# Attention stage: new per-unit schedule for stack transposes, denominators, row maxima and the shared misc PSUM bank

A Trainium2 kernel in raw Bass, reviewed for correctness before it was run.

## The reference

~~~python
import numpy as np
import jax
import jax.numpy as jnp
def _softmax(x, axis=-1):
    return jax.nn.softmax(x, axis=axis)
def _gelu(x):
    return jax.nn.gelu(x, approximate=True)
def _silu(x):
    return jax.nn.silu(x)
def _sigmoid(x):
    return jax.nn.sigmoid(x)
def _layernorm(x, axis=-1, eps=1e-05):
    m = jnp.mean(x, axis=axis, keepdims=True)
    v = jnp.var(x, axis=axis, keepdims=True)
    return (x - m) / jnp.sqrt(v + eps)
def _scatter_add(tgt, idx, src, axis=0):
    return tgt.at[idx].add(src)
def _segment_sum(src, seg, n):
    return jax.ops.segment_sum(src, seg, n)
kernel_name = 'mk_prb_d1_jaxref_r4_fc8c6e'
def setup_inputs(seed: int=0):
    np.random.seed(seed)
    _w = jnp.asarray
    def _L0_attn_setup():
        import jax, jax.numpy as jnp
        import numpy as np
        H = 16
        D_IN = 512
        D_H = D_IN // H
        key = jax.random.key(seed)
        k1, k2, k3 = jax.random.split(key, 3)
        b, L = (2, 512)
        x = jax.random.normal(k1, (b, L, D_IN), dtype=jnp.float32)
        W_qkv = jax.random.normal(k2, (3 * D_IN, D_IN), dtype=jnp.float32) * D_IN ** (-0.5)
        W_o = jax.random.normal(k3, (D_IN, D_IN), dtype=jnp.float32) * D_IN ** (-0.5)
        return {'x': x, 'W_qkv': W_qkv, 'W_o': W_o}
    _L0_attn_in = _L0_attn_setup()
    def _L0_ffn_setup():
        import jax, jax.numpy as jnp
        import numpy as np
        EPS = 1e-06
        Q_B = 128.0
        def layer_norm(x):
            mean = jnp.mean(x, axis=-1, keepdims=True)
            var = jnp.var(x, axis=-1, keepdims=True)
            return (x - mean) / jnp.sqrt(var + EPS)
        def absmax_quant(x):
            gamma = jnp.max(jnp.abs(x), axis=-1, keepdims=True)
            x_hat = jnp.clip(x * Q_B / gamma, -Q_B + EPS, Q_B - EPS)
            return x_hat * gamma / Q_B
        def ternarize_weights(w):
            gamma = jnp.mean(jnp.abs(w))
            return jnp.sign(jnp.round(w / (gamma + EPS))) * gamma
        def bitlinear(x, w):
            xn = layer_norm(x)
            x_hat = xn + jax.lax.stop_gradient(absmax_quant(xn) - xn)
            w_hat = w + jax.lax.stop_gradient(ternarize_weights(w) - w)
            return jnp.einsum('bsd,od->bso', x_hat, w_hat)
        key = jax.random.key(seed)
        k1, k2, k3 = jax.random.split(key, 3)
        B, S, D = (4, 512, 512)
        x = jax.random.normal(k1, (B, S, D), dtype=jnp.float32)
        w_fc = jax.random.normal(k2, (4 * D, D), dtype=jnp.float32) / np.sqrt(D)
        w_proj = jax.random.normal(k3, (D, 4 * D), dtype=jnp.float32) / np.sqrt(4 * D)
        return {'x': x, 'w_fc': w_fc, 'w_proj': w_proj}
    _L0_ffn_in = _L0_ffn_setup()
    _d = {'L0_attn_x': _L0_attn_in['x'], 'L0_attn_W_qkv': _L0_attn_in['W_qkv'], 'L0_attn_W_o': _L0_attn_in['W_o'], 'L0_ffn_w_fc': _L0_ffn_in['w_fc'], 'L0_ffn_w_proj': _L0_ffn_in['w_proj']}
    _x0 = _d['L0_attn_x']
    _d['L0_attn_x'] = jax.random.normal(jax.random.fold_in(jax.random.key(seed), 1), (8, 1024, 512), dtype=_x0.dtype)
    del _x0
    return _d
def reference(L0_attn_x, L0_attn_W_qkv, L0_attn_W_o, L0_ffn_w_fc, L0_ffn_w_proj):
    def _L0_attn_ref(x, W_qkv, W_o):
        import jax, jax.numpy as jnp
        import numpy as np
        H = 16
        D_IN = 512
        D_H = D_IN // H
        b, L, _ = x.shape
        qkv = jnp.einsum('bld,ed->ble', x, W_qkv)
        qkv = qkv.reshape(b, 3, H, L, D_H)
        Q, K, V = (qkv[:, 0], qkv[:, 1], qkv[:, 2])
        scores = jnp.einsum('bhqd,bhkd->bhqk', Q, K) * D_H ** (-0.5)
        attn = jax.nn.softmax(scores, axis=-1)
        out = jnp.einsum('bhqk,bhkd->bhqd', attn, V)
        out = out.transpose(0, 2, 1, 3).reshape(b, L, D_IN)
        return jnp.einsum('bld,ed->ble', out, W_o)
    def _L0_ffn_ref(x, w_fc, w_proj):
        import jax, jax.numpy as jnp
        import numpy as np
        EPS = 1e-06
        Q_B = 128.0
        def layer_norm(x):
            mean = jnp.mean(x, axis=-1, keepdims=True)
            var = jnp.var(x, axis=-1, keepdims=True)
            return (x - mean) / jnp.sqrt(var + EPS)
        def absmax_quant(x):
            gamma = jnp.max(jnp.abs(x), axis=-1, keepdims=True)
            x_hat = jnp.clip(x * Q_B / gamma, -Q_B + EPS, Q_B - EPS)
            return x_hat * gamma / Q_B
        def ternarize_weights(w):
            gamma = jnp.mean(jnp.abs(w))
            return jnp.sign(jnp.round(w / (gamma + EPS))) * gamma
        def bitlinear(x, w):
            xn = layer_norm(x)
            x_hat = xn + jax.lax.stop_gradient(absmax_quant(xn) - xn)
            w_hat = w + jax.lax.stop_gradient(ternarize_weights(w) - w)
            return jnp.einsum('bsd,od->bso', x_hat, w_hat)
        h = bitlinear(x, w_fc)
        h = jax.nn.gelu(h, approximate=False)
        return bitlinear(h, w_proj)
    x = L0_attn_x
    xn = _layernorm(x, axis=-1)
    x = x + _L0_attn_ref(xn, L0_attn_W_qkv, L0_attn_W_o) + _L0_ffn_ref(xn, L0_ffn_w_fc, L0_ffn_w_proj)
    return x
_drawn_inputs = setup_inputs
def setup_inputs(seed=0):
    import zlib
    import numpy as np
    out = dict(_drawn_inputs(seed))
    spreads = {}
    factors = {}
    for name, (base, spread) in spreads.items():
        noise = np.random.default_rng([zlib.crc32(name.encode()), seed]).standard_normal(out[name].shape)
        drawn = base * np.exp(spread * noise) if base else spread * noise
        out[name] = jnp.asarray(drawn.astype(out[name].dtype))
    for name, factor in factors.items():
        out[name] = (out[name] * factor).astype(out[name].dtype)
    return out
~~~

## The kernel before

This version passed the check below.

Parts that the change does not touch are left out, as marked.

~~~python
from contextlib import ExitStack
import concourse.bass as bass
from concourse import mybir
F32 = mybir.dt.float32
F32R = mybir.dt.float32r
F16 = mybir.dt.float16
ALU = mybir.AluOpType
ACT = mybir.ActivationFunctionType
AX = mybir.AxisListType
P = 128
B, L, D = 8, 1024, 512
H, DH = 16, 32
F = 4 * D
E3 = 3 * D
CD = D // P
CF = F // P
EPS_LN = 1e-5
EPS_BIT = 1e-6
TOP = 1024.0
BANK = 512
TT = 512
STEPS = B * L // TT
UNITS1 = CF // 2
THIRDS = E3 // BANK
HG = 4
GROUPS = B * H // HG
KT_N = L // P
UNITS = 2 * KT_N
STACK = 3 * DH
AUG = STACK + 2
HEAD = L * DH
POOLED = 6
def lin(g, k, c=0):
# ... lines 34 to 36 left out
    return r * (a * k) + (o * k + c)
def shift(g, d):
    return g + d if isinstance(g, int) else (g[0], g[1], g[2] + d)
def wait(eng, sem, value):
    if not isinstance(value, int) or value > 0:
        eng.wait_ge(sem, value)
def weight_stage(nc, W_qkv, W_o, w_fc, w_proj, keep):
    n_w = F * D
    with ExitStack() as ctx:
        sb = lambda name, shape, dt=F32: ctx.enter_context(nc.sbuf_tensor(name, shape, dt))
        sem = lambda name: ctx.enter_context(nc.semaphore(name))
# ... lines 48 to 59 left out
        ps = ctx.enter_context(nc.psum_tensor("weight_psum", [P, 4, BANK], F32))
        ps16 = ctx.enter_context(nc.psum_tensor("weight_psum16", [P, 3, 2 * BANK], F16))
        psw = ctx.enter_context(nc.psum_tensor("colsum_psum", [P, BANK], F32))
# ... lines 63 to 69 left out
        S = keep["scal"]
# ... lines 71 to 139 left out
        def _(pe):
# ... lines 141 to 158 left out
            for f in range(CF):
                unit16(16 + f, [t2[:, r, f * P:(f + 1) * P] for r in range(4)])
            pe.wait_ge(free32, len(u32))
            pe.wait_ge(ld["o"], 16)
            for c in range(CD):
# ... lines 164 to 184 left out
def token_stage(nc, x, qkv_dram, yx_dram, keep):
# ... lines 186 to 188 left out
    with ExitStack() as ctx:
        sb = lambda name, shape, dt=F32: ctx.enter_context(nc.sbuf_tensor(name, shape, dt))
        sem = lambda name: ctx.enter_context(nc.semaphore(name))
# ... lines 192 to 208 left out
        psA = ctx.enter_context(nc.psum_tensor("psA", [P, 4, BANK], F32))
        psB = ctx.enter_context(nc.psum_tensor("psB", [P, 2, BANK], F32))
        psC = ctx.enter_context(nc.psum_tensor("psC", [P, 2, BANK], F32))
# ... lines 212 to 222 left out
        S = keep["scal"]
        block = ctx.enter_context(nc.Block())
        last_adds = UNITS1 - 1
        PS = 9
        VS = 6
        def steps(eng, body):
            body(0, 0, True)
            body(1, 1, True)
# ... lines 231 to 240 left out
        def _(sp):
            sp.dma_start(xs[:, 0], x_v[0]).then_inc(x_loaded[0], 16)
            def body(t, s, has_next):
                if has_next:
                    nxt = shift(t, 1)
                    wait(sp, y_stored[1 - s], turn(nxt, 16))
                    sp.dma_start(xs[:, 1 - s], x_v[at(nxt)]).then_inc(x_loaded[1 - s], 16)
                for i in range(4):
                    sp.wait_ge(b_out, lin(t, 12, 3 * i + 3))
                    sp.dma_start(qkv_v[at(t)][:, i, :], qkv[:, i % 2, :]).then_inc(qkv_stored[i % 2], 16)
                sp.wait_ge(y_ready, lin(t, 4, 4))
                sp.dma_start(yx_v[at(t)], xs[:, s]).then_inc(y_stored[s], 16)
            steps(sp, body)
            for k in range(2):
                sp.wait_ge(y_stored[k], 16 * STEPS // 2)
                sp.wait_ge(qkv_stored[k], 16 * STEPS * 2)
        @block.gpsimd
        def _(pool):
# ... lines 259 to 276 left out
            def body(t, s, has_next):
                if has_next:
                    norm(shift(t, 1), 1 - s)
                for j in range(1, UNITS1):
                    pool.wait_ge(g_ready, lin(t, UNITS1, j + 1))
                    if j == 1:
                        wait(pool, st_full, lin(t, 1))
                    else:
                        pool.wait_ge(g_added, lin(t, last_adds, j - 1))
                    nc.gpsimd.tensor_tensor(gacc[:], g[:, 0, :] if j == 1 else gacc[:], g[:, j % 4, :],
                                            ALU.add).then_inc(g_added, 1)
                pool.wait_ge(var_ready, lin(t, 1, 1))
                nc.gpsimd.tensor_tensor(st[:, 5, :], st[:, 4, :], keep["powers"][:, 0:4], ALU.pow).then_inc(rs_ready, 1)
            norm(0, 0)
            steps(pool, body)
        @block.vector
        def _(dve):
# ... lines 294 to 316 left out
            def add_square(t, j):
                dve.wait_ge(sq_ready, lin(t, UNITS1, j + 1))
                if j == 1:
                    wait(dve, st_full, lin(t, 1))
                else:
                    dve.wait_ge(sq_added, lin(t, last_adds, j - 1))
                nc.vector.tensor_tensor(sqacc[:], sq[:, 0, :] if j == 1 else sqacc[:], sq[:, j % 2, :],
                                        ALU.add).then_inc(sq_added, 1)
            def body(t, s, has_next):
                if has_next:
                    stats(shift(t, 1), 1 - s)
                wait(dve, y_full, lin(t, 4))
                for j in range(UNITS1):
                    dve.wait_ge(g_ready, lin(t, UNITS1, j + 1))
                    pair = slice(2 * j, 2 * j + 2)
                    gj = g[:, j % 4, :].rearrange("p (a b) -> p a b", a=2)
                    nc.vector.tensor_scalar(hh[:, pair, :], gj, S["inv1"], None, ALU.mult).then_inc(hh_ready, 1)
                    if j >= 2:
                        add_square(t, j - 1)
                    dve.wait_ge(hh_ready, lin(t, UNITS1, j + 1))
                    nc.vector.scalar_tensor_tensor(hl[:, pair, :], gj, S["inv1"], hh[:, pair, :],
                                                   ALU.mult, ALU.subtract).then_inc(hl_ready, 1)
                    if j == 4 and has_next:
                        normed(shift(t, 1), 1 - s)
                add_square(t, UNITS1 - 1)
                if has_next:
                    low(shift(t, 1), 1 - s)
                k = [0]
                def link(ins):
# ... lines 346 to 349 left out
                nc.vector.tensor_scalar(st[:, 0:2, :], psC[:, (s + 4) % 2, 0:8].rearrange("p (a b) -> p a b", a=2),
                                        1.0 / F, None, ALU.mult).then_inc(st_out, 1)
                dve.wait_ge(st_out, lin(t, 1, 1))
                mean, ms, var, var_eps, rs, rv, ratio = (st[:, j, :] for j in (0, 1, 2, 4, 5, 3, 6))
                link(nc.vector.tensor_tensor(var, mean, mean, ALU.mult))
                link(nc.vector.tensor_tensor(var, ms, var, ALU.subtract))
                link(nc.vector.tensor_scalar(var, var, 0.0, None, ALU.max))
                nc.vector.tensor_scalar(var_eps, var, EPS_BIT, None, ALU.add).then_inc(var_ready, 1)
                link(nc.vector.reciprocal(rv, var))
                nc.vector.tensor_scalar(mean, mean, S["ninv1"], None, ALU.mult)
                link(nc.vector.tensor_tensor(ratio, var, rv, ALU.mult))
                dve.wait_ge(rs_ready, lin(t, 1, 1))
                link(nc.vector.scalar_tensor_tensor(st[:, 7, :], rs, S["gamma12"], ratio, ALU.mult, ALU.mult))
                for i in range(4):
                    dve.wait_ge(y_full, lin(t, 4, i + 1))
                    if i:
                        dve.wait_ge(y_ready, lin(t, 4, i))
                    else:
                        wait(dve, y_ready, lin(t, 4))
                    nc.vector.scalar_tensor_tensor(cen[:], keep["colsum"][:], st[:, 0, i:i + 1],
# ... lines 370 to 375 left out
            low(0, 0)
            steps(dve, body)
        @block.scalar
        def _(act):
# ... lines 380 to 383 left out
            def square(t, j):
                act.wait_ge(g_ready, lin(t, UNITS1, j + 1))
                if j >= 2:
                    act.wait_ge(sq_added, lin(t, last_adds, max(j - 2, 1)))
                else:
                    wait(act, sq_added, lin(t, last_adds))
                nc.scalar.activation(sq[:, j % 2, :], g[:, j % 4, :], ACT.Square).then_inc(sq_ready, 1)
            def body(t, s, has_next):
                for j in range(UNITS1):
                    act.wait_ge(a_full, lin(t, UNITS1, j + 1))
                    if j >= 4:
                        act.wait_ge(hl_ready, lin(t, UNITS1, j - 3))
                        act.wait_ge(g_added, lin(t, last_adds, max(j - 4, 1)))
                    else:
                        wait(act, hl_ready, lin(t, UNITS1, j - 3))
                        wait(act, g_added, lin(t, last_adds, j - 3))
# ... lines 400 to 404 left out
                for u in range(12):
                    i, third = divmod(u, THIRDS)
                    if u == 6 and has_next:
                        high(shift(t, 1), 1 - s)
                    act.wait_ge(b_full, lin(t, 12, u + 1))
                    if third == 0:
# ... lines 411 to 414 left out
            high(0, 0)
            steps(act, body)
        @block.tensor
        def _(pe):
            def transposes(t, s, first=False):
                pe.wait_ge(x2_ready, lin(t, 1, 1))
                for c in range(CD):
                    if c >= 2:
                        pe.wait_ge(xl_ready, lin(t, 4, c - 1))
                    elif not first:
                        wait(pe, cen_ready, lin(t, 4, c - 5))
                    for i in range(4):
# ... lines 427 to 429 left out
            def body(t, s, has_next):
                pe.wait_ge(xl_ready, lin(t, 4, 4))
                for j in range(UNITS1):
                    wait(pe, g_ready, lin(t, UNITS1, j - 1))
                    for b in range(2):
                        f = 2 * j + b
                        for c in range(CD):
                            w = keep["t1T"][:, c, f * P:(f + 1) * P]
                            for k, xx in enumerate((xh, xl)):
                                last = nc.tensor.matmul(psA[:, 2 * (j % 2) + b, :], w, xx[:, s, c, :],
                                                        start=(c == 0 and k == 0), stop=(c == CD - 1 and k == 1))
                    last.then_inc(a_full, 1)
                for u in range(12):
                    i, third = divmod(u, THIRDS)
                    if u == 6 and has_next:
                        transposes(shift(t, 1), 1 - s)
                    wait(pe, b_out, lin(t, 12, u - 1))
                    cols = slice(third * BANK, (third + 1) * BANK)
                    terms = [(xx, ww, c) for c in range(CD) for xx, ww in ((xh, "wh"), (xh, "wl"), (xl, "wh"))]
                    for k, (xx, ww, c) in enumerate(terms):
                        last = nc.tensor.matmul(psB[:, u % 2, :], xx[:, s, c, i * P:(i + 1) * P], keep[ww][:, c, cols],
                                                start=(k == 0), stop=(k == len(terms) - 1))
                    last.then_inc(b_full, 1)
                pe.wait_ge(g_added, lin(t, last_adds, last_adds))
                pe.wait_ge(sq_added, lin(t, last_adds, last_adds))
                if has_next:
                    pe.wait_ge(xl_ready, lin(t, 4, 8))
                else:
                    pe.wait_ge(cen_ready, lin(t, 4))
                for q, acc in enumerate((gacc, sqacc)):
                    for i in range(4):
                        for b in range(2):
                            last = nc.tensor.matmul(psC[:, (s + 4) % 2, 4 * q + i:4 * q + i + 1],
                                                    acc[:, b * BANK + i * P:b * BANK + (i + 1) * P],
                                                    keep["ones32"][:, 0:1], start=(b == 0), stop=(b == 1))
                last.then_inc(st_full, 1)
                pe.wait_ge(hl_ready, lin(t, UNITS1, UNITS1))
                for i in range(4):
                    if i == 1:
                        pe.wait_ge(st_out, lin(t, 1, 1))
                    elif i >= 2:
                        pe.wait_ge(cen_ready, lin(t, 4, i - 1))
                    for f in range(CF):
                        for k, h in enumerate((hh, hl)):
                            last = nc.tensor.matmul(psC[:, (s + 5 + i) % 2, :], h[:, f, i * P:(i + 1) * P],
                                                    keep["t2T"][:, f, :], start=(f == 0 and k == 0),
                                                    stop=(f == CF - 1 and k == 1))
                    last.then_inc(y_full, 1)
            transposes(0, 0, first=True)
            steps(pe, body)
DEN_STEPS = KT_N - POOLED + 1
MISC = {0: {0: ("D", 1, 1), 3: ("T", 0, 0), 4: ("T", 0, 1), 5: ("T", 0, 2)}, 1: {0: ("T", 0, 3)},
        2: {0: ("T", 1, 0), 1: ("T", 1, 1)}, 3: {0: ("T", 1, 2), 1: ("T", 1, 3)},
        5: {0: ("T", 2, 0), 1: ("T", 2, 1), 3: ("A", 0)}, 6: {0: ("T", 2, 2), 1: ("T", 2, 3)},
        7: {0: ("T", 3, 0), 1: ("T", 3, 1)}, 8: {0: ("T", 3, 2), 1: ("T", 3, 3), 3: ("A", 1)},
        10: {0: ("D", 0, 0)}, 11: {3: ("A", 2)}, 14: {3: ("A", 3)}}
MAXIMA = [0] + [5] * 12 + [4] + [0] * 2
BUILD = {1: (1, 2), 4: (1, 3), 8: (2, 0), 10: (2, 1)}
INVERT = {0: (1, 1, (0, 1)), 1: (1, 1, (2,)), 2: (1, 1, (3,)),
          13: (0, 0, (0,)), 14: (0, 0, (1, 2)), 15: (0, 0, (3,))}
def attention_stage(nc, qkv_dram, ot_dram, keep):
    per_head = 2 * KT_N
    scale = DH ** -0.5
    blocks = qkv_dram.rearrange("t e -> (t e)").rearrange("(m h p x) -> m p h x", h=HG, p=P, x=HEAD // P)
    with ExitStack() as ctx:
        sb = lambda name, shape, dt=F32: ctx.enter_context(nc.sbuf_tensor(name, shape, dt))
        sem = lambda name: ctx.enter_context(nc.semaphore(name))
        qn = sb("q_rows", [P, HG, KT_N, DH])
        kn = sb("k_rows", [P, HG, KT_N, DH])
        v = sb("v_rows", [P, 2, HG, KT_N, DH])
        qs = sb("q_stack", [P, 2, KT_N, 3, DH])
        ks = sb("k_stack", [P, 2, KT_N, 3, DH])
        qT = sb("q_stackT", [P, 2, HG, L], F32R)
        kT = sb("k_stackT", [P, 2, HG, L], F32R)
        pr = sb("probs", [P, 8, HG, BANK])
        acc = sb("probs_sum", [P, 2, HG, BANK])
        oraw = sb("out_raw", [P, 2, BANK])
        den = sb("denominators", [P, BANK])
        rden = sb("inverse_denominators", [P, 2, BANK])
        on = sb("out_normed", [P, 2, BANK])
        mx = sb("half_maxima", [P, HG, KT_N, 2])
        nm = sb("negated_maxima", [P, 2, KT_N])
        au = sb("maxima_parts", [P, 2, 2, KT_N])
        rows = sb("maxima_rows", [2 * KT_N, 2, P])
        psX = ctx.enter_context(nc.psum_tensor("scores_for_maxima", [P, 2, BANK], F32))
        psS = ctx.enter_context(nc.psum_tensor("scores", [P, 2, 2, BANK], F32))
        psO = ctx.enter_context(nc.psum_tensor("outputs", [P, BANK], F32))
        psM = ctx.enter_context(nc.psum_tensor("misc", [P, BANK], F32))
        qk_loaded, v_loaded = sem("qk_loaded"), [sem("v_loaded0"), sem("v_loaded1")]
        ones_set = sem("ones_set")
        hi_ready, lo_ready = sem("hi_ready"), sem("lo_ready")
        t_full, t_out = sem("stacks_transposed"), sem("stacksT_ready")
        x_full, max_done, aug_step = sem("max_scores_full"), sem("max_done"), sem("maxima_step")
        a_full, rows_ready = sem("maxima_transposed"), sem("maxima_rows_ready")
# ... lines 524 to 530 left out
        def slot(g):
            return g % 2 if isinstance(g, int) else g[2] % 2
        def turn(g, k):
            return k * (g // 2) if isinstance(g, int) else g[0] * k + (g[2] // 2) * k
        def at(g):
            return g if isinstance(g, int) else g[0] * g[1] + g[2]
        def groups(eng, body):
            body(-1, False, True)
            body(0, True, True)
            with eng.Fori(0, (GROUPS - 4) // 2) as m:
                body((m, 2, 1), True, True)
                body((m, 2, 2), True, True)
            body(GROUPS - 3, True, True)
            body(GROUPS - 2, True, True)
            body(GROUPS - 1, True, False)
        def builds(g, w, nxt):
            ahead, h = BUILD.get(w, (0, 0))
            last = isinstance(g, int) and g + ahead >= GROUPS
            return (shift(g, ahead), h) if ahead and nxt and not last else None
        def has_half(g, cur, back):
            return cur and not (back and isinstance(g, int) and g == 0)
        def misc(g, w, cur, nxt):
            return {k: e for k, e in MISC.get(w, {}).items()
                    if (nxt if e[0] != "D" else has_half(g, cur, e[1]))}
        def freed(g, e):
            if e[0] == "T":
                return t_out, lin(shift(g, 1), 4 * HG, 4 * e[1] + e[2] + 1)
            if e[0] == "A":
                return rows_ready, lin(shift(g, 1), HG, e[1] + 1)
            return d_out, lin(shift(g, -e[1]), 2, e[2] + 1)
        @block.sync
        def _(sp):
            def load_block(dst, g, section):
                group = at(g)
                return sp.dma_start(dst.rearrange("p h i d -> p h (i d)"), blocks[group + (group // 4) * 8 + 4 * section])
            def load_qk(g):
                wait(sp, lo_ready, lin(g, 2 * HG))
                load_block(qn[:], g, 0).then_inc(qk_loaded, 16)
                load_block(kn[:], g, 1).then_inc(qk_loaded, 16)
            def load_maxima(g, h):
                sp.wait_ge(rows_ready, lin(g, HG, h + 1))
                sp.dma_start(qT[STACK:AUG, slot(g), h, :].bitcast(F32).rearrange("a (i c) -> a i c", c=P),
                             rows[:, h % 2, :]).then_inc(aug_loaded[h], 16)
            def store_ot(g, hf):
                sp.wait_ge(on_ready, lin(g, 2, hf + 1))
                sp.dma_start(ot_dram[at(g)][hf], on[:, hf, :]).then_inc(ot_stored[hf], 16)
            def body(g, cur, nxt):
                n = shift(g, 1)
                if nxt:
                    wait(sp, pv_done, lin(g, UNITS))
                    load_block(v[:, slot(n)], n, 2).then_inc(v_loaded[slot(n)], 16)
                for w in range(UNITS):
                    for e in misc(g, w, cur, nxt).values():
                        if e[0] == "A":
                            load_maxima(n, e[1])
                    for back, hf, quarters in [INVERT[w]] if w in INVERT else []:
                        if quarters[-1] == 3 and has_half(g, cur, back):
                            store_ot(shift(g, -back), hf)
                    if w == 5 and nxt and not (isinstance(g, int) and g == GROUPS - 2):
                        load_qk(shift(g, 2))
            load_qk(0)
            groups(sp, body)
            store_ot(GROUPS - 1, 1)
            for hf in range(2):
                sp.wait_ge(ot_stored[hf], 16 * GROUPS)
        @block.gpsimd
        def _(pool):
            def build(g, h):
                for k, (src, dst, hi, lo) in enumerate(((kn, ks, 0, 1), (qn, qs, 0, 2))):
                    pool.wait_ge(hi_ready, lin(g, 2 * HG, 2 * h + k + 1))
                    nc.gpsimd.tensor_tensor(dst[:, h % 2].bitcast(F32R)[:, :, lo, :], src[:, h], dst[:, h % 2, :, hi, :],
                                            ALU.subtract).then_inc(lo_ready, 1)
            def add(g, hf, j):
# ... lines 604 to 606 left out
                if j > 1:
                    pool.wait_ge(added, lin(g, 2 * (POOLED - 1), (POOLED - 1) * hf + j - 1))
                nc.gpsimd.tensor_tensor(acc[:, hf], pr[:, 0] if j == 1 else acc[:, hf], pr[:, j],
                                        ALU.add).then_inc(added, 1)
            def normalise(g, hf):
# ... lines 612 to 614 left out
                nc.gpsimd.tensor_tensor(on[:, hf, :], oraw[:, hf, :], rden[:, hf, :], ALU.mult).then_inc(on_ready, 1)
            def body(g, cur, nxt):
                for w in range(UNITS):
                    if cur and 1 <= w % 8 < POOLED:
                        add(g, w // 8, w % 8)
                    if builds(g, w, nxt):
                        build(*builds(g, w, nxt))
                    for back, hf, quarters in [INVERT[w]] if w in INVERT else []:
                        if quarters[-1] == 3 and has_half(g, cur, back):
                            normalise(shift(g, -back), hf)
            build(0, 0)
            build(0, 1)
            groups(pool, body)
            normalise(GROUPS - 1, 1)
        @block.scalar
        def _(act):
            def build(g, h):
                act.wait_ge(qk_loaded, lin(g, 32, 32))
                wait(act, t_full, lin(g, 4 * HG, 4 * h - 4))
                for src, dst, step in ((kn, ks, 2), (qn, qs, 1)):
                    hi = dst[:, h % 2].bitcast(F32R)[:, :, 0:step + 1:step, :]
                    nc.scalar.copy(hi, src[:, h].unsqueeze(2).to_broadcast([P, KT_N, 2, DH])).then_inc(hi_ready, 1)
            def exp(g, w, hp):
                act.wait_ge(s_full, lin(g, 2 * UNITS, 2 * w + hp + 1))
                if hp == 0:
                    j, q = w % 8, w // 8 - 1
                    wait(act, pv_done, lin(g, UNITS, w - 7))
                    if j < POOLED:
                        wait(act, added, lin(g, 2 * (POOLED - 1), (POOLED - 1) * q + max(j, 1)))
                    else:
                        wait(act, d_full, lin(g, 2, q + 1))
                nc.scalar.activation(pr[:, w % 8, 2 * hp:2 * hp + 2, :], psS[:, hp], ACT.Exp,
                                     scale=scale).then_inc(exp_done, 1)
            def evacuate(g, h, q):
                act.wait_ge(t_full, lin(g, 4 * HG, 4 * h + q + 1))
                dst = (kT, qT)[q // 2]
                nc.scalar.copy(dst[0:STACK, slot(g), h, (q % 2) * BANK:(q % 2 + 1) * BANK],
                               psM[0:STACK, :]).then_inc(t_out, 1)
            def out_raw(g, hf):
                act.wait_ge(pv_done, lin(g, UNITS, 8 * hf + 8))
                wait(act, on_ready, lin(g, 2, hf - 1))
                nc.scalar.copy(oraw[:, hf, :], psO[:]).then_inc(oraw_out, 1)
            def denominators(g, hf):
                act.wait_ge(d_full, lin(g, 2, hf + 1))
                wait(act, inverted, lin(g, 8, 4 * hf))
                nc.scalar.copy(den[:], psM[:]).then_inc(d_out, 1)
            def body(g, cur, nxt):
                n = shift(g, 1)
                for w in range(UNITS):
                    entries = misc(g, w, cur, nxt)
                    if cur:
                        exp(g, w, 0)
                    if 0 in entries and entries[0][0] == "T":
                        evacuate(n, entries[0][1], entries[0][2])
                    if cur:
                        exp(g, w, 1)
                    for k, e in entries.items():
                        if e[0] == "T" and k:
                            evacuate(n, e[1], e[2])
                        elif e[0] == "D":
                            denominators(shift(g, -e[1]), e[2])
                    if builds(g, w, nxt):
                        build(*builds(g, w, nxt))
                    if cur and w == 0 and not (isinstance(g, int) and g == 0):
                        out_raw(shift(g, -1), 1)
                    if cur and w == 8:
                        out_raw(g, 0)
            build(0, 0)
            build(0, 1)
            groups(act, body)
            out_raw(GROUPS - 1, 1)
            denominators(GROUPS - 1, 1)
        @block.vector
        def _(dve):
            def maximum(g, r):
                dve.wait_ge(x_full, lin(g, per_head * HG, r + 1))
                h, t, kh = r // per_head, r % per_head // 2, r % 2
                nc.vector.tensor_reduce(mx[:, h, t, kh:kh + 1], psX[:, r % 2, :], axis=AX.X, op=ALU.max).then_inc(max_done, 1)
            def split_maxima(g, h):
                dve.wait_ge(max_done, lin(g, per_head * HG, per_head * (h + 1)))
                wait(dve, a_full, lin(g, HG, h - 1))
                nc.vector.tensor_reduce(nm[:, h % 2, :], mx[:, h], axis=AX.X, op=ALU.max, negate=True).then_inc(aug_step, 1)
                dve.wait_ge(aug_step, lin(g, 3 * HG, 3 * h + 1))
                nc.vector.tensor_copy(au[:, h % 2, 0, :].bitcast(F32R), nm[:, h % 2, :]).then_inc(aug_step, 1)
                dve.wait_ge(aug_step, lin(g, 3 * HG, 3 * h + 2))
                nc.vector.tensor_tensor(au[:, h % 2, 1, :].bitcast(F32R), nm[:, h % 2, :], au[:, h % 2, 0, :],
                                        ALU.subtract).then_inc(aug_step, 1)
            def copy_rows(g, h):
                dve.wait_ge(a_full, lin(g, HG, h + 1))
                wait(dve, aug_loaded[h % 2 + 2 * (1 - h // 2)], lin(g, 16, 16 * (h // 2)))
                nc.vector.tensor_copy(rows[:, h % 2, :], psM[0:2 * KT_N, 0:P]).then_inc(rows_ready, 1)
            def invert(g, hf, quarters):
                if quarters[0] == 0:
                    dve.wait_ge(d_out, lin(g, 2, hf + 1))
                    wait(dve, on_ready, lin(g, 2, hf - 1))
                for q in quarters:
                    cols = slice(q * P, (q + 1) * P)
                    nc.vector.reciprocal(rden[:, hf, cols], den[:, cols]).then_inc(inverted, 1)
            def body(g, cur, nxt):
                n = shift(g, 1)
                r = 0
                for w in range(UNITS):
                    for k in range(MAXIMA[w] if nxt else 0):
                        maximum(n, r)
                        r += 1
                        if r % per_head == 0:
                            split_maxima(n, r // per_head - 1)
                    for e in misc(g, w, cur, nxt).values():
                        if e[0] == "A":
                            copy_rows(n, e[1])
                    for back, hf, quarters in [INVERT[w]] if w in INVERT else []:
                        if has_half(g, cur, back):
                            invert(shift(g, -back), hf, quarters)
            nc.vector.memset(kT[STACK:AUG, :, :, :].bitcast(F32), 1.0).then_inc(ones_set, 1)
            groups(dve, body)
            invert(GROUPS - 1, 1, range(4))
        @block.tensor
        def _(pe):
            def scores(g, w, hp):
                hf, i = divmod(w, KT_N)
                wait(pe, exp_done, lin(g, 2 * UNITS, 2 * w + hp - 1))
                if w == 0:
                    if hp == 0:
                        pe.wait_ge(t_out, lin(g, 4 * HG, 4 * HG))
                    for h in (2 * hp, 2 * hp + 1):
                        pe.wait_ge(aug_loaded[h], lin(g, 16, 16))
                for k in range(2):
                    h = 2 * hp + k
                    last = nc.tensor.matmul(psS[:, hp, k, :], kT[0:AUG, slot(g), h, i * P:(i + 1) * P],
                                            qT[0:AUG, slot(g), h, hf * BANK:(hf + 1) * BANK], start=True, stop=True)
                last.then_inc(s_full, 1)
            def outputs(g, w, pair):
                hf, i = divmod(w, KT_N)
                if pair == 0:
                    pe.wait_ge(exp_done, lin(g, 2 * UNITS, 2 * w + 2))
                    if w == 0:
                        pe.wait_ge(v_loaded[slot(g)], turn(g, 16) + 16)
                    if i == 0:
                        wait(pe, oraw_out, lin(g, 2, hf))
                for h in (2 * pair, 2 * pair + 1):
                    last = nc.tensor.matmul(psO[32 * h:32 * h + 32, :], v[:, slot(g), h, i, :], pr[:, w % 8, h, :],
                                            start=(i == 0), stop=(i == KT_N - 1))
                if pair == 1:
                    last.then_inc(pv_done, 1)
            def max_scores(g, r):
                h, t, kh = r // per_head, r % per_head // 2, r % 2
                if r % per_head == 0:
                    pe.wait_ge(t_out, lin(g, 4 * HG, 4 * h + 4))
                wait(pe, max_done, lin(g, per_head * HG, r - 1))
                nc.tensor.matmul(psX[:, r % 2, :], qT[0:STACK, slot(g), h, t * P:(t + 1) * P],
                                 kT[0:STACK, slot(g), h, kh * BANK:(kh + 1) * BANK], start=True, stop=True).then_inc(x_full, 1)
            def transposes(g, h, q):
                pe.wait_ge(lo_ready, lin(g, 2 * HG, 2 * h + q // 2 + 1))
                src = (ks, qs)[q // 2][:, h % 2].rearrange("p i r d -> p i (r d)")
                for k in range(4):
                    last = nc.tensor.transpose(psM[0:STACK, k * P:(k + 1) * P], src[:, 4 * (q % 2) + k, :], keep["id32"][:])
                last.then_inc(t_full, 1)
            def maxima_rows(g, h):
                pe.wait_ge(aug_step, lin(g, 3 * HG, 3 * h + 3))
                nc.tensor.transpose(psM[0:2 * KT_N, 0:P], au[:, h % 2].rearrange("p a i -> p (a i)"),
                                    keep["id32"][:]).then_inc(a_full, 1)
            def denominators(g, hf, k):
                if k == 0:
                    pe.wait_ge(exp_done, lin(g, 2 * UNITS, UNITS * (hf + 1)))
                part = pr[:, POOLED + k] if k < DEN_STEPS - 1 else acc[:, hf]
                if k == DEN_STEPS - 1:
                    pe.wait_ge(added, lin(g, 2 * (POOLED - 1), (POOLED - 1) * (hf + 1)))
                for h in range(HG):
                    last = nc.tensor.matmul(psM[32 * h:32 * h + 32, :], keep["ones32"][:, 0:32], part[:, h, :],
                                            start=(k == 0), stop=(k == DEN_STEPS - 1))
                if k == DEN_STEPS - 1:
                    last.then_inc(d_full, 1)
            def entry(g, e, before):
                if before:
                    wait(pe, *before)
                if e[0] == "T":
                    transposes(shift(g, 1), e[1], e[2])
                elif e[0] == "A":
                    maxima_rows(shift(g, 1), e[1])
                else:
                    denominators(shift(g, -e[1]), e[2], 0)
                return freed(g, e)
            def body(g, cur, nxt):
                n = shift(g, 1)
                first = isinstance(g, int) and g == 0
                before = None if isinstance(g, int) and g < 0 else freed(shift(g, -1), ("A", 3))
                for w in range(UNITS):
                    entries = misc(g, w, cur, nxt)
                    prev = (g, w - 1) if w else (shift(g, -1), UNITS - 1)
                    begin, todo = sum(MAXIMA[:w]), MAXIMA[w] if nxt else 0
                    for k in range(6):
                        if cur and k < 2:
                            scores(g, w, k)
                        if cur and 2 <= k < 4 and (w or not first):
                            outputs(*prev, k - 2)
                        if k in entries:
                            before = entry(g, entries[k], before)
                        elif 0 in entries and entries[0][0] == "D" and k < DEN_STEPS:
                            denominators(shift(g, -entries[0][1]), entries[0][2], k)
                        for r in range(begin + todo * k // 4, begin + min(todo * (k + 1) // 4, todo)):
                            max_scores(n, r)
            pe.wait_ge(ones_set, 1)
            groups(pe, body)
            for pair in range(2):
                outputs(GROUPS - 1, UNITS - 1, pair)
            wait(pe, *freed(GROUPS - 1, ("D", 0, 0)))
            for k in range(DEN_STEPS):
                denominators(GROUPS - 1, 1, k)
def output_stage(nc, ot_dram, yx_dram, out, keep):
    ot_v = ot_dram.rearrange("(b g) f p q -> b f p g q", g=HG)
    yx_v = yx_dram.rearrange("(b p f i) d -> b f p i d", p=P, f=2, i=4)
    out_v = out.rearrange("b (p f i) d -> b f p i d", p=P, f=2, i=4)
    with ExitStack() as ctx:
        sb = lambda name, shape, dt=F32: ctx.enter_context(nc.sbuf_tensor(name, shape, dt))
        sem = lambda name: ctx.enter_context(nc.semaphore(name))
        ot = sb("attention_out", [P, 2, HG, BANK])
        y = sb("x_plus_ffn", [P, 2, 4, D])
        ps = ctx.enter_context(nc.psum_tensor("projected", [P, 4, BANK], F32))
        loaded = [sem("ot_loaded0"), sem("ot_loaded1")]
        y_loaded = [sem("y_loaded0"), sem("y_loaded1")]
        stored = [sem("out_stored0"), sem("out_stored1")]
# ... lines 836 to 878 left out
def build(nc, x, W_qkv, W_o, w_fc, w_proj, out):
    qkv_dram = nc.dram_tensor("qkv_scratch", (B * L, E3), F32).ap()
    yx_dram = nc.dram_tensor("x_plus_ffn_scratch", (B * L, D), F32).ap()
    ot_dram = nc.dram_tensor("attention_scratch", (GROUPS, 2, P, BANK), F32).ap()
    with ExitStack() as ctx:
        sb = lambda name, shape, dt=F32: ctx.enter_context(nc.sbuf_tensor(name, shape, dt))
# ... lines 885 to 889 left out
        names = ("scale", "unscale", "gamma1", "gamma2", "inv1", "ninv1", "gamma12")
        keep["scal"] = {k: scalars[:, j:j + 1] for j, k in enumerate(names)}
        with ExitStack() as weights:
            wsb = lambda name, shape, dt: weights.enter_context(nc.sbuf_tensor(name, shape, dt))
# ... lines 894 to 902 left out
_INS = ["L0_attn_x", "L0_attn_W_qkv", "L0_attn_W_o", "L0_ffn_w_fc", "L0_ffn_w_proj"]
def kernel(**inputs):
# ... lines 905 to 909 left out
    for name in _INS:
        a = np.ascontiguousarray(inputs[name])
        arrays[f"in_{name}"] = a
        args.append(nc.dram_tensor(f"in_{name}", a.shape, mybir.dt.from_np(a.dtype), kind="ExternalInput").ap())
    out = nc.dram_tensor("out_0", (B, L, D), F32, kind="ExternalOutput").ap()
    build(nc, *args, out)
    r = run_bass_kernel_spmd(nc, [arrays], core_ids=[0])
    return r.results[0]["out_0"]
~~~

## The change

The attention stage interleaves score, output, transpose, maxima and denominator work on TensorE, with one PSUM bank `psM` shared by the transposes, maxima rows and denominators. The change spreads that work over eight sub-steps per unit, pulls the first two transposes of a group into the last unit of the group two earlier, and splits the three denominator steps into separate entries. Row-maxima matmuls start in unit 0 and wait only for the half of the q stack they read. The aim is to keep TensorE fed while ScalarE evacuates `psM`.

~~~diff
--- before.py
+++ after.py
@@ -477,16 +477,18 @@
                     last.then_inc(y_full, 1)
             transposes(0, 0, first=True)
             steps(pe, body)
 DEN_STEPS = KT_N - POOLED + 1
-MISC = {0: {0: ("D", 1, 1), 3: ("T", 0, 0), 4: ("T", 0, 1), 5: ("T", 0, 2)}, 1: {0: ("T", 0, 3)},
-        2: {0: ("T", 1, 0), 1: ("T", 1, 1)}, 3: {0: ("T", 1, 2), 1: ("T", 1, 3)},
-        5: {0: ("T", 2, 0), 1: ("T", 2, 1), 3: ("A", 0)}, 6: {0: ("T", 2, 2), 1: ("T", 2, 3)},
-        7: {0: ("T", 3, 0), 1: ("T", 3, 1)}, 8: {0: ("T", 3, 2), 1: ("T", 3, 3), 3: ("A", 1)},
-        10: {0: ("D", 0, 0)}, 11: {3: ("A", 2)}, 14: {3: ("A", 3)}}
-MAXIMA = [0] + [5] * 12 + [4] + [0] * 2
+MISC = {0: {3: ("T", 1, 0, 2), 7: ("T", 1, 0, 3)}, 1: {3: ("T", 1, 1, 0), 7: ("T", 1, 1, 1)},
+        2: {1: ("D", 1, 1, 0), 3: ("D", 1, 1, 1), 5: ("D", 1, 1, 2)},
+        3: {3: ("T", 1, 1, 2), 7: ("T", 1, 1, 3)}, 4: {5: ("A", 0)},
+        5: {3: ("T", 1, 2, 0), 7: ("T", 1, 2, 1)}, 6: {3: ("T", 1, 2, 2), 7: ("T", 1, 2, 3)},
+        7: {3: ("T", 1, 3, 0)}, 8: {3: ("T", 1, 3, 1), 7: ("A", 1)}, 9: {3: ("T", 1, 3, 2), 7: ("T", 1, 3, 3)},
+        10: {1: ("D", 0, 0, 0), 3: ("D", 0, 0, 1), 5: ("D", 0, 0, 2)}, 11: {3: ("A", 2)}, 14: {1: ("A", 3)},
+        15: {3: ("T", 2, 0, 0), 7: ("T", 2, 0, 1)}}
+MAXIMA = [3, 5] + [4] * 4 + [5] * 8 + [0] * 2
 BUILD = {1: (1, 2), 4: (1, 3), 8: (2, 0), 10: (2, 1)}
-INVERT = {0: (1, 1, (0, 1)), 1: (1, 1, (2,)), 2: (1, 1, (3,)),
+INVERT = {3: (1, 1, (0,)), 4: (1, 1, (1,)), 5: (1, 1, (2,)), 6: (1, 1, (3,)),
           13: (0, 0, (0,)), 14: (0, 0, (1, 2)), 15: (0, 0, (3,))}
 def attention_stage(nc, qkv_dram, ot_dram, keep):
     per_head = 2 * KT_N
     scale = DH ** -0.5
@@ -549,13 +551,16 @@
             return (shift(g, ahead), h) if ahead and nxt and not last else None
         def has_half(g, cur, back):
             return cur and not (back and isinstance(g, int) and g == 0)
         def misc(g, w, cur, nxt):
-            return {k: e for k, e in MISC.get(w, {}).items()
-                    if (nxt if e[0] != "D" else has_half(g, cur, e[1]))}
+            def has(e):
+                if e[0] == "D":
+                    return has_half(g, cur, e[1])
+                return nxt and not (e[0] == "T" and isinstance(g, int) and g + e[1] >= GROUPS)
+            return {k: e for k, e in MISC.get(w, {}).items() if has(e)}
         def freed(g, e):
             if e[0] == "T":
-                return t_out, lin(shift(g, 1), 4 * HG, 4 * e[1] + e[2] + 1)
+                return t_out, lin(shift(g, e[1]), 4 * HG, 4 * e[2] + e[3] + 1)
             if e[0] == "A":
                 return rows_ready, lin(shift(g, 1), HG, e[1] + 1)
             return d_out, lin(shift(g, -e[1]), 2, e[2] + 1)
         @block.sync
@@ -658,30 +663,30 @@
                 act.wait_ge(d_full, lin(g, 2, hf + 1))
                 wait(act, inverted, lin(g, 8, 4 * hf))
                 nc.scalar.copy(den[:], psM[:]).then_inc(d_out, 1)
             def body(g, cur, nxt):
-                n = shift(g, 1)
                 for w in range(UNITS):
                     entries = misc(g, w, cur, nxt)
                     if cur:
                         exp(g, w, 0)
-                    if 0 in entries and entries[0][0] == "T":
-                        evacuate(n, entries[0][1], entries[0][2])
+                    if 3 in entries and entries[3][0] == "T":
+                        evacuate(shift(g, entries[3][1]), *entries[3][2:])
                     if cur:
                         exp(g, w, 1)
-                    for k, e in entries.items():
-                        if e[0] == "T" and k:
-                            evacuate(n, e[1], e[2])
-                        elif e[0] == "D":
-                            denominators(shift(g, -e[1]), e[2])
+                    if 7 in entries and entries[7][0] == "T":
+                        evacuate(shift(g, entries[7][1]), *entries[7][2:])
+                    if 5 in entries and entries[5][0] == "D":
+                        denominators(shift(g, -entries[5][1]), entries[5][2])
                     if builds(g, w, nxt):
                         build(*builds(g, w, nxt))
                     if cur and w == 0 and not (isinstance(g, int) and g == 0):
                         out_raw(shift(g, -1), 1)
                     if cur and w == 8:
                         out_raw(g, 0)
             build(0, 0)
             build(0, 1)
+            for q in range(2):
+                evacuate(0, 0, q)
             groups(act, body)
             out_raw(GROUPS - 1, 1)
             denominators(GROUPS - 1, 1)
         @block.vector
@@ -757,10 +762,10 @@
                 if pair == 1:
                     last.then_inc(pv_done, 1)
             def max_scores(g, r):
                 h, t, kh = r // per_head, r % per_head // 2, r % 2
-                if r % per_head == 0:
-                    pe.wait_ge(t_out, lin(g, 4 * HG, 4 * h + 4))
+                if r % KT_N == 0:
+                    pe.wait_ge(t_out, lin(g, 4 * HG, 4 * h + 3 + t // 4))
                 wait(pe, max_done, lin(g, per_head * HG, r - 1))
                 nc.tensor.matmul(psX[:, r % 2, :], qT[0:STACK, slot(g), h, t * P:(t + 1) * P],
                                  kT[0:STACK, slot(g), h, kh * BANK:(kh + 1) * BANK], start=True, stop=True).then_inc(x_full, 1)
             def transposes(g, h, q):
@@ -784,37 +789,42 @@
                                             start=(k == 0), stop=(k == DEN_STEPS - 1))
                 if k == DEN_STEPS - 1:
                     last.then_inc(d_full, 1)
             def entry(g, e, before):
-                if before:
+                if before and not (e[0] == "D" and e[3]):
                     wait(pe, *before)
                 if e[0] == "T":
-                    transposes(shift(g, 1), e[1], e[2])
+                    transposes(shift(g, e[1]), *e[2:])
                 elif e[0] == "A":
                     maxima_rows(shift(g, 1), e[1])
                 else:
-                    denominators(shift(g, -e[1]), e[2], 0)
+                    denominators(shift(g, -e[1]), *e[2:])
                 return freed(g, e)
             def body(g, cur, nxt):
                 n = shift(g, 1)
                 first = isinstance(g, int) and g == 0
-                before = None if isinstance(g, int) and g < 0 else freed(shift(g, -1), ("A", 3))
+                before = freed(shift(g, -1), ("T", 2, 0, 1) if nxt else ("A", 3))
                 for w in range(UNITS):
                     entries = misc(g, w, cur, nxt)
                     prev = (g, w - 1) if w else (shift(g, -1), UNITS - 1)
+                    own = {0: cur, 2: cur, 4: cur and (w or not first), 6: cur and (w or not first)}
+                    steps = [k for k in range(8) if own.get(k) or k in entries]
                     begin, todo = sum(MAXIMA[:w]), MAXIMA[w] if nxt else 0
-                    for k in range(6):
-                        if cur and k < 2:
-                            scores(g, w, k)
-                        if cur and 2 <= k < 4 and (w or not first):
-                            outputs(*prev, k - 2)
+                    for a, k in enumerate(steps):
                         if k in entries:
                             before = entry(g, entries[k], before)
-                        elif 0 in entries and entries[0][0] == "D" and k < DEN_STEPS:
-                            denominators(shift(g, -entries[0][1]), entries[0][2], k)
-                        for r in range(begin + todo * k // 4, begin + min(todo * (k + 1) // 4, todo)):
+                        elif k < 4:
+                            scores(g, w, k // 2)
+                        else:
+                            outputs(*prev, k // 2 - 2)
+                        for r in range(begin + todo * a // len(steps), begin + todo * (a + 1) // len(steps)):
                             max_scores(n, r)
+                    for r in range(begin, begin + todo if not steps else begin):
+                        max_scores(n, r)
             pe.wait_ge(ones_set, 1)
+            transposes(0, 0, 0)
+            pe.wait_ge(t_out, 1)
+            transposes(0, 0, 1)
             groups(pe, body)
             for pair in range(2):
                 outputs(GROUPS - 1, UNITS - 1, pair)
             wait(pe, *freed(GROUPS - 1, ("D", 0, 0)))
~~~

## The check

The check is the build for the chip, then a run in the instruction-level simulator with its race detector on. The run must end, and the outputs must be finite and agree with the reference within bounds. The ways it can end:

A. it passes
B. a data race: two accesses to the same memory (SBUF, PSUM or DRAM) that nothing orders, a PSUM bank conflict among them
C. a semaphore race: a wait that different increments can meet, or an increment or clear that is not ordered with a wait and can change what the wait sees
D. deadlock or hang: instructions wait on each other for ever, whether the build finds the cycle, the simulator stops, or the run times out
E. NaN or inf turns up in an output or on the way
F. wrong values: finite, but they differ from the reference by more than the check allows
G. a read of memory that was never written or still holds another tile's data, or an access out of bounds
H. the build refuses the kernel: no space, an operand or instruction that the hardware rules do not allow, or a check of the builder such as low-precision accumulation
I. the chip stops the program with an error

## The review, before the run

Constants: KT_N = 8, UNITS = 16, HG = 4, GROUPS = 32, DEN_STEPS = 3. `MAXIMA` sums to 8 + 16 + 40 = 64 = 16·4, so every maximum is issued once.

**Transpose counts.** Each group makes 16 increments of `t_full` and `t_out`. Two come early, from the prologue or from `15: {3: ("T", 2, 0, 0), 7: ("T", 2, 0, 1)}`. The other fourteen come from units 0–9 of the next body. Group 30 drops the early pair through `g + e[1] >= GROUPS`, and the last body starts from `("A", 3)`. These counts match.

**psM ownership.** `before` chains each user to its predecessor's evacuation. For g = -1 it is `t_out >= 2`, which the prologue provides. Denominator steps 1 and 2 skip the wait, and no transpose falls between them. Safe.

**Early writes to kT.** In unit 15, `evacuate` writes `kT[..., slot(g+2), 0, ...]`, the slot that `scores` of group g reads. ScalarE runs `exp(g, 15, 0)` first. That waits for the last scores on heads 0 and 1, and only head 0 is overwritten. Safe.

**Stacks.** `build(g+1, 2)` needs head 0 transposed (unit 0), and `build(g+1, 3)` needs head 1 (unit 3). `build(g+2, 0)` and `build(g+2, 1)` need heads 2 and 3 (units 6 and 9). All are issued earlier.

**Denominators.** `pr` slots 6 and 7 are rewritten in units 6, 7, 14 and 15 behind `d_full`, which units 2 and 10 raise. `den` is guarded by `inverted`, and the inversions in units 3–6 and 13–15 follow. Safe.

**Maxima rows.** A(0) to A(3) need 16, 32, 48 and 64 maxima. The totals before units 4, 8, 11 and 14 are 16, 34, 49 and 64. Safe.

**Wait in max_scores.** `4 * h + 3 + t // 4` is the right dependency: both kT halves plus one qT half. What remains is whether TensorE issues those transposes before the wait.
- r = 8 (unit 2) needs T(0,3) from unit 0. Safe.
- r = 16 (unit 4) needs T(1,2) from unit 3. Safe.
- r = 32 (unit 7) needs T(2,2) from unit 6. Safe.
- r = 48 falls in unit 10 and needs T(3,2) from unit 9. Safe.
- r = 0 falls in unit 0 and needs T(0,2), which is issued in that same unit. This needs the exact step order.

In body(-1), `cur` is false, so unit 0 has `steps = [3, 7]`. T(0,2) comes first, then r = 0. This works.

In body(0), `first` removes the outputs, so `steps = [0, 2, 3, 7]` and todo = 3. After a = 0 the range is 0 to 3·1//4 = 0. After a = 1 (k = 2, the second scores) it is 0 to 3·2//4 = 1, so `max_scores(1, 0)` is emitted there. The transpose `("T", 1, 0, 2)` sits at k = 3, which is a = 2, one step later.

`max_scores(1, 0)` executes `pe.wait_ge(t_out, ...)` for 16 + 3 = 19. The increments available are 2 (prologue) + 14 + 2 (body -1) = 18. The nineteenth is ScalarE's evacuation of T(1,0,2). ScalarE waits for `t_full >= 19`, which only that transpose raises, and TensorE has it queued behind its own wait. Matmuls and waits on TensorE stay in program order; the Trainium skill's TensorE page allows only weight loads to be pulled ahead. Nothing else increments `t_out`.

Later bodies have the same order: `steps = [0, 2, 3, 4, 6, 7]`, and 3·2//6 = 1 again places r = 0 before k = 3.

No earlier failure shows. The prologue and body(-1) trace through cleanly, shapes and operands are unchanged, and tuple unpacking of the two- and four-field entries is consistent. The place that deserves the least trust is the division of `MAXIMA[0] = 3` over `steps` in unit 0.

A 3%, B 2%, C 1%, D 91%, E 0%, F 1%, G 1%, H 1%, I 0%.
Forecast: D.

## The result

The version deadlocked.

~~~text
DeadlockException: Deadlock detected!
simulate(): machine quiescent with 27 timeline(s) still parked — deadlock:
  core 0 I-5599: parked on SemWait { wait: SyncWait { sync_type: semaphore, id: 162, ant_name: Some("maxima_rows_ready"), wait_mode: sem_ge_imm, wait_value: Some(5), wait_reg: None }, receive_overhead_ns: 0 }
  core 0 I-5836: parked on SemWait { wait: SyncWait { sync_type: semaphore, id: 168, ant_name: Some("exp_done"), wait_mode: sem_ge_imm, wait_value: Some(4), wait_reg: None }, receive_overhead_ns: 35 }
  core 0 I-5838: parked on DeviceAcquire { device: Engine { engine: Pool, component: WAIT_STAGE }, role: OTHER, parts: DeviceParts { mask: 65535, mode: 0 } }
  core 0 I-5840: parked on DeviceAcquire { device: Engine { engine: Pool, component: WAIT_STAGE }, role: OTHER, parts: DeviceParts { mask: 65535, mode: 0 } }
  core 0 I-5842: parked on DeviceAcquire { device: Engine { engine: Pool, component: WAIT_STAGE }, role: OTHER, parts: DeviceParts { mask: 65535, mode: 0 } }
  core 0 I-6338: parked on SemWait { wait: SyncWait { sync_type: semaphore, id: 156, ant_name: Some("stacks_transposed"), wait_mode: sem_ge_imm, wait_value: Some(19), wait_reg: None }, receive_overhead_ns: 8 }
  core 0 I-6340: parked on DeviceAcquire { device: Engine { engine: Activation, component: WAIT_STAGE }, role: OTHER, parts: DeviceParts { mask: 65535, mode: 0 } }
  core 0 I-6342: parked on DeviceAcquire { device: Engine { engine: Activation, component: WAIT_STAGE }, role: OTHER, parts: DeviceParts { mask: 65535, mode: 0 } }
  core 0 I-6344: parked on DeviceAcquire { device: Engine { engine: Activation, component: WAIT_STAGE }, role: OTHER, parts: DeviceParts { mask: 65535, mode: 0 } }
  core 0 I-6346: parked on DeviceAcquire { device: Engine { engine: Activation, component: WAIT_STAGE }, role: OTHER, parts: DeviceParts { mask: 65535, mode: 0 } }
  core 0 I-6348: parked on DeviceAcquire { device: Engine { engine: Activation, component: WAIT_STAGE }, role: OTHER, parts: DeviceParts { mask: 65535, mode: 0 } }
  core 0 I-6350: parked on DeviceAcquire { device: Engine { engine: Activation, component: WAIT_STAGE }, role: OTHER, parts: DeviceParts { mask: 65535, mode: 0 } }
  core 0 I-6352: parked on DeviceAcquire { device: Engine { engine: Activation, component: WAIT_STAGE }, role: OTHER, parts: DeviceParts { mask: 65535, mode: 0 } }
  core 0 I-7684: parked on SemWait { wait: SyncWait { sync_type: semaphore, id: 158, ant_name: Some("max_scores_full"), wait_mode: sem_ge_imm, wait_value: Some(65), wait_reg: None }, receive_overhead_ns: 7 }
[cut]
~~~

## The repair

A later version passed the same check. Against the failing version:

~~~diff
--- before.py
+++ after.py
@@ -472,19 +472,19 @@
                     for f in range(CF):
                         for k, h in enumerate((hh, hl)):
                             last = nc.tensor.matmul(psC[:, (s + 5 + i) % 2, :], h[:, f, i * P:(i + 1) * P],
                                                     keep["t2T"][:, f, :], start=(f == 0 and k == 0),
                                                     stop=(f == CF - 1 and k == 1))
                     last.then_inc(y_full, 1)
             transposes(0, 0, first=True)
             steps(pe, body)
 DEN_STEPS = KT_N - POOLED + 1
-MISC = {0: {3: ("T", 1, 0, 2), 7: ("T", 1, 0, 3)}, 1: {3: ("T", 1, 1, 0), 7: ("T", 1, 1, 1)},
+MISC = {0: {1: ("T", 1, 0, 2), 7: ("T", 1, 0, 3)}, 1: {3: ("T", 1, 1, 0), 7: ("T", 1, 1, 1)},
         2: {1: ("D", 1, 1, 0), 3: ("D", 1, 1, 1), 5: ("D", 1, 1, 2)},
         3: {3: ("T", 1, 1, 2), 7: ("T", 1, 1, 3)}, 4: {5: ("A", 0)},
         5: {3: ("T", 1, 2, 0), 7: ("T", 1, 2, 1)}, 6: {3: ("T", 1, 2, 2), 7: ("T", 1, 2, 3)},
         7: {3: ("T", 1, 3, 0)}, 8: {3: ("T", 1, 3, 1), 7: ("A", 1)}, 9: {3: ("T", 1, 3, 2), 7: ("T", 1, 3, 3)},
         10: {1: ("D", 0, 0, 0), 3: ("D", 0, 0, 1), 5: ("D", 0, 0, 2)}, 11: {3: ("A", 2)}, 14: {1: ("A", 3)},
         15: {3: ("T", 2, 0, 0), 7: ("T", 2, 0, 1)}}
 MAXIMA = [3, 5] + [4] * 4 + [5] * 8 + [0] * 2
 BUILD = {1: (1, 2), 4: (1, 3), 8: (2, 0), 10: (2, 1)}
 INVERT = {3: (1, 1, (0,)), 4: (1, 1, (1,)), 5: (1, 1, (2,)), 6: (1, 1, (3,)),
@@ -662,20 +662,21 @@
             def denominators(g, hf):
                 act.wait_ge(d_full, lin(g, 2, hf + 1))
                 wait(act, inverted, lin(g, 8, 4 * hf))
                 nc.scalar.copy(den[:], psM[:]).then_inc(d_out, 1)
             def body(g, cur, nxt):
                 for w in range(UNITS):
                     entries = misc(g, w, cur, nxt)
                     if cur:
                         exp(g, w, 0)
-                    if 3 in entries and entries[3][0] == "T":
-                        evacuate(shift(g, entries[3][1]), *entries[3][2:])
+                    for e in (entries.get(1), entries.get(3)):
+                        if e and e[0] == "T":
+                            evacuate(shift(g, e[1]), *e[2:])
                     if cur:
                         exp(g, w, 1)
                     if 7 in entries and entries[7][0] == "T":
                         evacuate(shift(g, entries[7][1]), *entries[7][2:])
                     if 5 in entries and entries[5][0] == "D":
                         denominators(shift(g, -entries[5][1]), entries[5][2])
                     if builds(g, w, nxt):
                         build(*builds(g, w, nxt))
                     if cur and w == 0 and not (isinstance(g, int) and g == 0):
~~~

## Which parts matter

Each of these was run through the same check:

- only the part of the repair at lines 481 to 481 (from `MISC = {0: {3: ("T", 1, 0, 2), 7: ("T", 1, 0, 3)}, 1: {3: ("T", 1, 1, `) of the failing version: deadlocked, as before
- only the part of the repair at lines 671 to 672 (from `if 3 in entries and entries[3][0] == "T":`) of the failing version: deadlocked, as before

## Why

The fault is an order on TensorE in unit 0. It comes from `MISC = {0: {3: ("T", 1, 0, 2), 7: ("T", 1, 0, 3)}, ...`, from `MAXIMA = [3, 5] + ...`, and from the new rule that spreads maxima over `steps`: `range(begin + todo * a // len(steps), begin + todo * (a + 1) // len(steps))`.

In `body(0, True, True)`, `first` removes the two outputs, so `steps` is [0, 2, 3, 7] and todo is 3. After a = 0 the bound is 3·1//4 = 0. After a = 1, which is the second `scores`, it is 3·2//4 = 1. `max_scores(1, 0)` is therefore emitted there, one step before the entry at key 3.

Code order on TensorE is: `scores(0, 0, 0)`, `scores(0, 0, 1)`, `max_scores(1, 0)`, then `transposes(1, 0, 2)`. Code order on ScalarE is: `exp(0, 0, 0)`, `evacuate(1, 0, 2)`, then `exp(0, 0, 1)`.

`max_scores(1, 0)` begins with `pe.wait_ge(t_out, lin(g, 4 * HG, 4 * h + 3 + t // 4))`, which is 16 + 3 = 19. The increments before it are 2 from the prologue, 14 from units 0–9 of body(-1), and 2 from its unit 15, which makes 18. The nineteenth belongs to `evacuate(1, 0, 2)`. That waits for `t_full` at 16 + 2 + 1 = 19, which only `transposes(1, 0, 2)` raises. The transpose stands behind TensorE's own wait, so neither engine can move.

The message agrees:
- `stacks_transposed` with wait value 19 is ScalarE in `evacuate(1, 0, 2)`.
- `max_scores_full` with 65 is VectorE in `maximum(1, 0)`, since 64 + 0 + 1 = 65.
- `maxima_rows_ready` with 5 is the sync engine in `load_maxima(1, 0)`, since 4 + 0 + 1 = 5.
- `exp_done` with 4 is, by the Pool lines that follow it, GpSimd; the count falls short because `exp(0, 0, 1)` sits behind the stuck evacuation. The line that builds this wait is left out, but the stall follows.

TensorE's own parked line is not among those printed. Its wait on `t_out` at 19 is read from the code.

The repair has two parts, and both are needed.
- `MISC = {0: {1: ("T", 1, 0, 2), ...` moves the transpose to key 1. In body(0) `steps` becomes [0, 1, 2, 7]. The bound is still 1 after a = 1, but a = 1 is now the transpose, so `max_scores(1, 0)` follows it. In later bodies `steps` is [0, 1, 2, 4, 6, 7] and 3·2//6 = 1 gives the same order.
- `for e in (entries.get(1), entries.get(3)):` makes ScalarE evacuate a transpose held at key 1. The `e[0] == "T"` test skips the D and A entries at key 1 in units 2, 10 and 14.

Each part alone deadlocked. With only the table line, ScalarE looks at keys 3 and 7 and never evacuates the moved transpose. By the code the stop then comes already in body(-1): `max_scores(0, 0)` wants `t_out` at 3, the prologue gave 2, and ScalarE waits for `t_full` at 4. With only the ScalarE lines, unit 0 still holds its transpose at key 3, so nothing in the order changes. The messages of these two runs are not printed, so where each one stopped is arithmetic.

The repair cures the fault: it places the producer ahead of the wait and leaves the wait intact. The wait value in `max_scores` is correct. The regrouped denominators, the early transposes in unit 15 and the `INVERT` table play no part in this cycle.

## On a chip

The same program would hang on the chip and end in a timeout. The Trainium skill's TensorE page says that matmuls stay in program order and only weight loads are pulled ahead, so the transpose could not overtake the stuck wait, and its page on debugging hangs lists unsatisfiable semaphore waits as a cause. No chip run is shown.

## The review in hindsight

The review forecast D, and the run gave D with the value it predicted: `stacks_transposed` parked at 19. The deciding step was to stop at unit granularity only where it was enough. The review cleared r = 8, 16, 32 and 48 because their transposes lie in earlier units. It then noted that r = 0 shares unit 0 with its transpose and worked out `steps` for both body(-1) and body(0).

Tracing body(-1) alone would have misled. There `steps` is [3, 7] and the transpose comes first, so the first pass through the new code works. The review went on to the first body with `cur` true, where the two `scores` steps push the first maximum ahead of key 3.

One small gap remains: r = 24, 40 and 56 also wait under the new `r % KT_N == 0` test and were not listed. They fall in units 6, 9 and 12, after their transposes in units 3, 6 and 9, so the conclusion is unaffected.

## What to carry to other kernels

When a schedule table and a proportional spreading rule together decide an in-order engine's program, write out the emitted order for the prologue and for every variant of the body: the one without scores, the first full one, the steady state and the last ones. Here body(-1) was sound and body(0) deadlocked. For each wait, check that any instruction of the producing chain which runs on the waiting engine comes earlier there, not merely in the same unit. When an entry moves to another key, update each engine that reads the table by key: here the table line alone still deadlocked.
